# A change to a kernel

A Trainium2 kernel in Tile for eight cores. Each change is traced through the code before it is run; then its result is given, and at the end why.

## The inputs

From the reference program:

~~~python
kernel_name = 'mk_adaln_d1_jaxref_r8_888ff4'
~~~

The reference program's inputs, by name, type and shape, before any split over the cores:

~~~text
L0_attn_x: bfloat16 [1, 2048, 256]
L0_attn_rms_w: bfloat16 [256]
L0_attn_wq: bfloat16 [256, 256]
L0_attn_wk: bfloat16 [256, 64]
L0_attn_wv: bfloat16 [256, 64]
L0_attn_wo: bfloat16 [256, 256]
L0_ffn_gate_weight: bfloat16 [16, 256]
L0_ffn_e_score_correction_bias: bfloat16 [16]
L0_ffn_gate_w: bfloat16 [16, 128, 256]
L0_ffn_up_w: bfloat16 [16, 128, 256]
L0_ffn_down_w: bfloat16 [16, 256, 128]
L0_ffn_sh_gate_w: bfloat16 [256, 256]
L0_ffn_sh_up_w: bfloat16 [256, 256]
L0_ffn_sh_down_w: bfloat16 [256, 256]
L0_c: bfloat16 [1, 256]
L0_wmod: bfloat16 [256, 1536]
~~~

## The kernel

This version passes the check below.

~~~python
import ml_dtypes
import numpy as np
import concourse.bass as bass
from concourse import mybir
from concourse.libnrt import PhysicalAddress, get_dma_mask_from_physical
A = mybir.AluOpType
F = mybir.ActivationFunctionType
X = mybir.AxisListType.X
BF = mybir.dt.bfloat16
F32 = mybir.dt.float32
HF = mybir.dt.float16
AX8 = ("core_a", "core_b", "hbm")
NEG = -1e30
CFG = {'acp': ['V', 'V'], 'x2c': ['V', 'A'], 'dg': ['V', 'V'], 'h': ['V', 'A'], 'r2': ['A', 'P'], 'wdir': [(0, 0), (0, 1), (0, 2), (0, 3), (1, 0), (1, 1)], 'wpool': [(0, 6), (0, 7), (0, 8), (1, 1), (1, 2), (1, 8)]}
LAST = 1
ORDER = """
max:0 wpc rs2c modq modb gs kr pws pwsc trigA xid:1 red:0:3 xid:0 vaug red:0:1 red:0:0 score:0 gate red:0:2 qh:1:0 qh:1:1 sub:0:1 natdg sub:0:3 exp:0:1 spin:8
spin:0 sub:0:2 exp:0:3 sub:0:0 spin:3 exp:0:2 spin:2 max:1 exp:0:0 pack red:1:3 spin:14 gab packc red:1:0
spin:1 pv:0:1 gbc red:1:2 pv:0:2 trigB pv:0:3 pv:0:0 red:1:1 woG score:1 recip:0 at:0 sub:1:3 sub:1:1 exp:1:3
atr:0 sub:1:0 acp:0 exp:1:1 sub:1:2 waitA aout:0 dsh exp:1:0 pv:1:3 bn:0 pv:1:1 spin:7 exp:1:2 aggr:0 spin:17
pv:1:0 x2c:0 r2:0 pv:1:2 shw spin:16 recip:1 spin:4 table dg:0 spin:20 at:1 z2:0 h2:0:0 waitB atr:1 acp:1
spin:5 h2:0:1 aout:1 logits:0 gu:0:0 bn:1 tanh:0 rsc:0 R:0:0 gu:0:1 aggr:1 R:0:1 R:0:2 silu:0:0 vadd:1 nm:1
R:0:4 R:0:3 r2:1 gu:0:2 x2c:1 R:0:5 R:0:6 uc:0:0 gu:0:7 R:0:7 dg:1 silu:0:1 act:0:0 R:0:8 silu:0:2 R:0:9 z2:1
spin:22 uc:0:1 R:0:10 gu:0:5 h2:1:0 h2:1:1 act:0:1 R:0:11 silu:0:7 down:0:0 R:0:12 silu:0:5 logits:1 R:0:13
gu:1:5 tanh:1 uc:0:7 R:1:0 rsc:1 uc:0:2 wtr:0 gu:1:7 R:1:1 act:0:7 R:1:2 wcp:0 silu:1:5 R:1:3 R:1:4 uc:0:5
gu:0:3 R:1:5 act:0:2 silu:1:7 R:1:6 uc:1:5 R:1:7 gu:1:2 silu:0:3 R:1:8 act:0:5 R:1:9 uc:1:7 w:0 gu:0:6 R:1:10
silu:1:2 R:1:11 act:1:7 uc:0:3 gu:1:3 R:1:12 uc:1:2 R:1:13 silu:0:6 act:1:5 wtr:1 gu:1:6 silu:1:3 wcp:1 uc:0:6
act:1:2 act:1:3 gu:0:8 silu:1:6 gu:0:4 uc:1:6 act:0:6 silu:0:8 w:1 gu:1:4 act:1:6 silu:0:4 act:0:8 uc:0:4
gu:1:0 act:0:3 silu:1:4 gu:1:8 act:1:4 silu:1:0 act:0:4 wei:0:2 gu:1:1 wei:0:3 silu:1:8 wei:0:7 act:1:0
down:0:3 uc:1:8 wei:0:1 down:0:2 silu:1:1 wei:0:4 wei:0:8 down:0:1 wei:0:5 act:1:1 down:0:7 wei:0:6 down:0:4
down:0:8 down:0:5 act:1:8 down:0:6 down:1:0 wei:1:3 fin:0 wei:1:2 wei:1:7 down:1:3 wei:1:5 wei:1:6 down:1:7
wei:1:1 wei:1:4 down:1:5 down:1:2 down:1:6 wei:1:8 down:1:4 down:1:1 down:1:8 fin:1
"""
def input_shard_spec():
    return {
        "L0_ffn_gate_w": (AX8, None, None),
        "L0_ffn_up_w": (AX8, None, None),
        "L0_ffn_down_w": (AX8, None, None),
        "L0_ffn_sh_gate_w": (AX8, None),
        "L0_ffn_sh_up_w": (AX8, None),
        "L0_ffn_sh_down_w": (AX8, None),
    }
def _tables():
    d = np.arange(16)
    inv = 1.0 / 10000.0 ** (np.arange(0, 16, 2) / 16.0)
    sgn = np.where(d % 2 == 0, -1.0, 1.0)
    rope = np.zeros((8, 128, 896), np.float32)
    mask = np.zeros((8, 128, 288 + 512), np.float32)
    i = np.arange(32)[:, None]
    for c in range(8):
        pos = 256 * c - 64 + np.arange(320)
        ang = np.maximum(pos, 0)[None, :] * inv[d // 2][:, None]
        cos, sin = np.cos(ang), np.sin(ang) * sgn[:, None]
        q = np.concatenate([0.25 * cos[:, 64:], -0.25 * sin[:, 64:]], 0)
        rope[c, :, 0:256] = np.tile(q, (4, 1))
        rope[c, :, 256:576] = np.tile(cos, (8, 1))
        rope[c, :, 576:896] = np.tile(np.concatenate([sin, -sin], 0), (4, 1))
        jj = np.arange(96)[None, :]
        for v in range(3):
            ok = (jj >= i) & (jj <= i + 64)
            if c == 0 and v < 2:
                ok = ok & (jj >= 64 - 32 * v)
            mask[c, :, 96 * v : 96 * v + 96] = np.tile(np.where(ok, 0.0, NEG), (4, 1))
        j = np.arange(128)[None, :]
        for v in range(2):
            for t in range(2):
                qi = 32 * t + i
                ok = (j >= qi) & (j <= qi + 64)
                if c == 0 and v == 0:
                    ok = ok & (j >= 64)
                o = 288 + (v * 2 + t) * 128
                mask[c, :, o : o + 128] = np.tile(np.where(ok, 0.0, NEG), (4, 1))
    ident = np.eye(128, dtype=np.float32)
    onehot = np.tile(np.eye(32, dtype=np.float32), (4, 4))
    const = np.concatenate([ident, onehot], 1)
    b = ml_dtypes.bfloat16
    return rope.astype(np.float16), mask.astype(b), const.astype(b)
def kernel(tc, ins, outs):
    nc = tc.nc
    S, V, G, T, SP = nc.scalar, nc.vector, nc.gpsimd, nc.tensor, nc.sync
    x_d = ins["L0_attn_x"][0]
    out = outs[0]
    rope_np, mask_np, const_np = _tables()
    rope_d = nc.inline_tensor(rope_np, name="rope_t")
    mask_d = nc.inline_tensor(mask_np, name="mask_t")
    const_d = nc.inline_tensor(const_np, name="const_t")
    with (
        tc.sbuf_pool(name="sb", bufs=1) as sb,
        tc.sbuf_pool(name="wk", bufs=3) as wk,
        tc.psum_pool(name="ps", bufs=8) as ps,
        tc.tile_pool(name="dr", bufs=1, space=bass.MemoryType.DRAM) as dr,
    ):
        def bank(name, dt=F32):
            return ps.tile([128, 512 if dt == F32 else 1024], dt, name=name, tag="bk")
        def sbt(shape, dt, name):
            return sb.tile(shape, dt, name=name)
        warm = sbt([128, 512], BF, "warm")
        G.memset(warm[:], 0.0)
        epsln = sbt([128, 2], F32, "epsln")
        G.memset(epsln[:, 0:1], 1e-5)
        G.memset(epsln[:, 1:2], 1e-6)
        mhalf = sbt([128, 1], F32, "mhalf")
        G.memset(mhalf[:], -0.5)
        onesm = sbt([128, 128], BF, "onesm")
        G.memset(onesm[:], 1.0 / 256.0)
        xh = sbt([128, 256], BF, "xh")
        G.memset(xh[64:128, :], 0.0)
        gs8 = sbt([128, 2, 8], F32, "gs8")
        G.memset(gs8[:], NEG)
        vaug = sbt([128, 4, 4, 17], HF, "vaug")
        G.memset(vaug[:], 1.0)
        S.preload_act_table_set("natural_log_exp_and_others")
        xt = sbt([128, 2, 256], BF, "xt")
        const = sbt([128, 256], BF, "const")
        crt = sbt([128, 2], BF, "crt")
        rmt = sbt([128, 2], BF, "rmt")
        gwn = sbt([32, 128], BF, "gwn")
        wmod = sbt([128, 2, 1536], BF, "wmod")
        wm_d = ins["L0_wmod"].rearrange("(c p) n -> p c n", p=128)
        natg = sbt([128, 2, 256], BF, "natg")
        natu = sbt([128, 2, 256], BF, "natu")
        natd = sbt([128, 2, 2, 128], BF, "natd")
        nats = sbt([96, 256], BF, "nats")
        wq = sbt([128, 2, 256], BF, "wq")
        wkb = sbt([128, 2, 64], BF, "wkb")
        wvb = sbt([128, 2, 64], BF, "wvb")
        wo = sbt([128, 2, 256], BF, "wo")
        rope = sbt([128, 896], HF, "rope")
        mask = sbt([128, 800], BF, "mask")
        biasb = sbt([128, 16], BF, "biasb")
        for arm in tc.SwitchCoreId([mybir.EngineType.SP], n=128):
            rank = arm.logical % 8
            halo = (rank + 7) % 8 * 256 + 192
            SP.dma_start(out=xt[:], in_=x_d[rank * 256 : rank * 256 + 256, :].rearrange("(t p) f -> p t f", p=128))
            SP.dma_start(out=crt[:], in_=ins["L0_c"].rearrange("o (c p) -> p (o c)", p=128))
            SP.dma_start(out=xh[0:64, :], in_=x_d[halo : halo + 64, :])
            SP.dma_start(out=wmod[:, :, 0:512], in_=wm_d[:, :, 0:512])
            SP.dma_start(out=const[:], in_=const_d[:])
            SP.dma_start(out=rmt[:], in_=ins["L0_attn_rms_w"].rearrange("(c p) -> p c", p=128))
            SP.dma_start(out=wkb[:], in_=ins["L0_attn_wk"].rearrange("(c p) n -> p c n", p=128))
            SP.dma_start(out=wq[:], in_=ins["L0_attn_wq"].rearrange("(c p) n -> p c n", p=128))
            SP.dma_start(out=rope[:], in_=rope_d[rank : rank + 1].rearrange("o p w -> (o p) w"))
            SP.dma_start(out=wvb[:], in_=ins["L0_attn_wv"].rearrange("(c p) n -> p c n", p=128))
            SP.dma_start(out=natg[:], in_=ins["L0_ffn_gate_w"].rearrange("n f h -> f n h"))
            SP.dma_start(out=natu[:], in_=ins["L0_ffn_up_w"].rearrange("n f h -> f n h"))
            SP.dma_start(out=mask[:], in_=mask_d[rank : rank + 1].rearrange("o p w -> (o p) w"))
            SP.dma_start(out=wmod[:, :, 512:1536], in_=wm_d[:, :, 512:1536])
            SP.dma_start(out=gwn[:], in_=ins["L0_ffn_gate_weight"].rearrange("n (c p) -> (n c) p", p=128))
            SP.dma_start(out=nats[0:32, :], in_=ins["L0_ffn_sh_gate_w"][:])
            SP.dma_start(out=nats[32:64, :], in_=ins["L0_ffn_sh_up_w"][:])
            SP.dma_start(out=nats[64:96, :], in_=ins["L0_ffn_sh_down_w"][:])
        SP.dma_start(out=natd[:], in_=ins["L0_ffn_down_w"].rearrange("n (c p) f -> p n c f", p=128))
        SP.dma_start(out=wo[:], in_=ins["L0_attn_wo"].rearrange("(c p) n -> p c n", p=128))
        SP.dma_start(
            out=biasb[:], in_=ins["L0_ffn_e_score_correction_bias"][:].partition_broadcast(128)
        )
        ident = const[:, 0:128]
        idh = sbt([128, 128], HF, "idh")
        onehot = const[:, 128:256]
        wpkA = sbt([128, 1216], BF, "wpkA")
        wpkB = sbt([128, 512], BF, "wpkB")
        wallA = sbt([128, 8, 1216], BF, "wallA")
        wallB = sbt([128, 8, 512], BF, "wallB")
        fin = [sbt([128, 256], BF, f"fin{t}") for t in range(2)]
        every = [sbt([128, 8, 256], BF, f"every{t}") for t in range(2)]
        with tc.collective(
            replica_groups=[list(range(8))],
            shared_outs=[wallA[:], wallB[:], every[0][:], every[1][:]],
            sems=4,
        ) as cc, tc.manual_schedule(
            engines={mybir.EngineType.PE, mybir.EngineType.Activation, mybir.EngineType.DVE, mybir.EngineType.Pool}
        ):
            wps = bank("wps")
            def spin(k, n=256):
                for _ in range(k):
                    T.matmul(wps[:, 0:n], lhsT=warm[:, 0:128], rhs=warm[:, 0:n], start=True, stop=True)
            spin(12)
            ec = sbt([128, 2], F32, "ec")
            cs = sbt([128, 2], HF, "cs")
            S.activation(out=ec[:], in_=crt[:], func=F.Exp, scale=-1.0)
            S.activation(out=ec[:], in_=ec[:], func=F.Ln, bias=1.0)
            S.activation(out=ec[:], in_=ec[:], func=F.Exp, scale=-1.0)
            for c in range(2):
                S.mul(cs[:, c : c + 1], crt[:, c : c + 1], ec[:, c : c + 1])
            modp = bank("modp")
            for k, j in enumerate((0, 1, 2, 3)):
                for c in range(2):
                    T.matmul(modp[:, k : k + 1], lhsT=wmod[:, c, j * 128 : j * 128 + 128], rhs=cs[:, c : c + 1], start=c == 0, stop=c == 1)
            spin(1, 128)
            st = sbt([128, 3, 6], F32, "st")
            mv = sbt([128, 3, 2], F32, "mv")
            for k, src in enumerate((xt[:, 0, :], xt[:, 1, :], xh[:])):
                V.bn_stats(out=st[:, k, :], in_=src)
            for k in range(3):
                V.bn_aggr(out=mv[:, k, :], in_=st[:, k, :])
            rstd = sbt([128, 3], F32, "rstd")
            S.activation(out=rstd[:], in_=mv[:, :, 1], func=F.Ln, bias=epsln[:, 0:1])
            S.activation(out=rstd[:], in_=rstd[:], func=F.Exp, scale=-0.5)
            xc = sbt([128, 3, 256], HF, "xc")
            dg = sbt([128, 3, 128], HF, "dg")
            for k, src in enumerate((xt[:, 0, :], xt[:, 1, :], xh[:])):
                V.tensor_scalar(out=xc[:, k, :], in0=src, scalar1=mv[:, k, 0:1], scalar2=None, op0=A.subtract)
            for k in range(3):
                V.tensor_scalar(out=dg[:, k, :], in0=ident, scalar1=rstd[:, k : k + 1], scalar2=None, op0=A.mult)
            moda = sbt([128, 2, 2], F32, "moda")
            modr = sbt([128, 2, 2], F32, "modr")
            S.copy(out=moda[:, 0, :], in_=modp[:, 0:2])
            S.activation(out=moda[:, 1, :], in_=modp[:, 2:4], func=F.Copy, bias=1.0)
            G.tensor_tensor(out=modr[:], in0=moda[:], in1=rmt[:].unsqueeze(1).broadcast_to([128, 2, 2]), op=A.mult)
            wqA = sbt([128, 4, 2, 4, 2, 16], HF, "wqA")
            wkA = sbt([128, 2, 2, 4, 2, 16], HF, "wkA")
            wks = wkb[:].rearrange("p c (g d) -> p (c g) d", g=4)
            wkd = wkA[:].rearrange("p a c g u d -> p a u (c g) d")
            for a in range(2):
                G.tensor_copy(out=wkd[:, a, a], in_=wks)
                for e in range(2):
                    G.tensor_copy(out=wkd[:, a, 1 - a, :, e::2], in_=wks[:, :, 1 - e :: 2])
            wqs = wq[:].rearrange("p c (g r d) -> p r (c g) d", g=4, r=4)
            wqd = wqA[:].rearrange("p r c g s d -> p s r (c g) d")
            G.tensor_copy(out=wqd[:, 0], in_=wqs)
            G.tensor_copy(out=idh[:], in_=ident)
            biasp = sbt([128, 16], F32, "biasp")
            zT = [bank(f"zT{c}") for c in range(2)]
            zS = [bank(f"zS{c}") for c in range(2)]
            for z, c in ((zT, 1), (zS, 0), (zT, 0), (zS, 1)):
                if True:
                    cc_ = slice(c * 128, c * 128 + 128)
                    T.matmul(z[c][:, 64:192], lhsT=xc[:, 0, cc_], rhs=dg[:, 0, :], start=True, stop=True)
                    T.matmul(z[c][:, 192:320], lhsT=xc[:, 1, cc_], rhs=dg[:, 1, :], start=True, stop=True)
                    T.matmul(z[c][:, 0:64], lhsT=xc[:, 2, cc_], rhs=dg[:, 2, 0:64], start=True, stop=True)
            hT = sbt([128, 2, 320], HF, "hT")
            sq = sbt([128, 2, 320], BF, "sq")
            for c in range(2):
                S.activation(out=sq[:, c, :], in_=zS[c][:, 0:320], func=F.Square, scale=moda[:, 1, c : c + 1], bias=moda[:, 0, c : c + 1])
                V.tensor_scalar(out=hT[:, 1 - c, :], in0=zT[1 - c][:, 0:320], scalar1=modr[:, 1, 1 - c : 2 - c], scalar2=modr[:, 0, 1 - c : 2 - c], op0=A.mult, op1=A.add)
            V.tensor_copy(out=wqd[:, 1], in_=wqs)
            kps = [bank("kA"), bank("kB")]
            qps = [bank("q0"), bank("q1")]
            msp = bank("msp")
            def kmm(s, c):
                T.matmul(kps[s][:, 0:320], lhsT=wkA[:, s, c].rearrange("p g u d -> p (g u d)"), rhs=hT[:, c, :], start=c == 1, stop=c == 0)
            def qmm(r):
                for c in range(2):
                    T.matmul(qps[r // 2][:, (r % 2) * 256 : (r % 2) * 256 + 256], lhsT=wqA[:, r, c].rearrange("p g s d -> p (g s d)"), rhs=hT[:, c, 64:320], start=c == 0, stop=c == 1)
            spin(2)
            kmm(0, 1)
            kmm(1, 1)
            T.matmul(msp[:, 0:320], lhsT=onesm[:], rhs=sq[:, 0, :], start=True, stop=False)
            kmm(0, 0)
            T.matmul(msp[:, 0:320], lhsT=onesm[:], rhs=sq[:, 1, :], start=False, stop=True)
            kmm(1, 0)
            qmm(2)
            qmm(3)
            qmm(0)
            qmm(1)
            pw0 = bank("pw0", BF)
            for h, nat in ((0, natg), (1, natu)):
                for n in range(2):
                    for c in range(2):
                        o = 512 * h + (n * 2 + c) * 128
                        T.transpose(pw0[:, o : o + 128], nat[:, n, c * 128 : c * 128 + 128], ident)
            vps = bank("vp")
            for b in range(4):
                for c in range(2):
                    T.matmul(vps[:, 256 + b : 257 + b], lhsT=sq[:, c, 64 * b : 64 * b + 128], rhs=onesm[:, 0:1], start=c == 0, stop=c == 1)
            for b in range(4):
                for c in range(2):
                    T.matmul(vps[:, b * 64 : b * 64 + 64], lhsT=hT[:, c, 64 * b : 64 * b + 128], rhs=wvb[:, c, :], start=c == 0, stop=c == 1)
            lnms = sbt([128, 320], F32, "lnms")
            rs2 = sbt([128, 320], HF, "rs2")
            S.activation(out=lnms[:, 0:192], in_=msp[:, 0:192], func=F.Ln, bias=epsln[:, 1:2])
            S.activation(out=rs2[:, 0:192], in_=lnms[:, 0:192], func=F.Exp, scale=-0.5)
            q1s = sbt([128, 512], HF, "q1s")
            S.copy(out=q1s[:], in_=qps[1][:])
            S.activation(out=lnms[:, 192:320], in_=msp[:, 192:320], func=F.Ln, bias=epsln[:, 1:2])
            S.activation(out=rs2[:, 192:320], in_=lnms[:, 192:320], func=F.Exp, scale=-0.5)
            rs2c = sbt([128, 4], F32, "rs2c")
            def op_wpc():
                S.copy(out=wpkA[:, 0:1024], in_=pw0[:, 0:1024])
            def op_rs2c():
                S.activation(out=rs2c[:], in_=vps[:, 256:260], func=F.Ln, bias=epsln[:, 1:2])
                S.activation(out=rs2c[:], in_=rs2c[:], func=F.Exp, scale=-0.5)
            k1 = sbt([128, 320], HF, "k1")
            k2 = sbt([128, 320], HF, "k2")
            khat = sbt([128, 320], HF, "khat")
            qtab = sbt([128, 256], HF, "qtab")
            def kpart(lo, hi):
                V.tensor_tensor(out=k1[:, lo:hi], in0=kps[0][:, lo:hi], in1=rope[:, 256 + lo : 256 + hi], op=A.mult)
                V.tensor_tensor(out=k2[:, lo:hi], in0=kps[1][:, lo:hi], in1=rope[:, 576 + lo : 576 + hi], op=A.mult)
            def kadd(lo, hi):
                V.tensor_tensor(out=k1[:, lo:hi], in0=k1[:, lo:hi], in1=k2[:, lo:hi], op=A.add)
            def krms(lo, hi):
                V.tensor_tensor(out=khat[:, lo:hi], in0=k1[:, lo:hi], in1=rs2[:, lo:hi], op=A.mult)
            def qtb(t):
                V.tensor_tensor(out=qtab[:, t * 128 : t * 128 + 128], in0=rope[:, t * 128 : t * 128 + 128], in1=rs2[:, 64 + t * 128 : 192 + t * 128], op=A.mult)
            qhat = sbt([128, 8, 4, 32], HF, "qhat")
            def op_qh(t, h):
                cs_ = slice(4 * t, 4 * t + 4)
                if True:
                    srcq = (qps[0], q1s)[h]
                    V.tensor_tensor(
                        out=qhat[:, cs_, 2 * h : 2 * h + 2, :].rearrange("p c r q -> p r c q"),
                        in0=srcq[:].rearrange("p (r c q) -> p r c q", r=2, c=8)[:, :, cs_],
                        in1=qtab[:].rearrange("p (c q) -> p c q", c=8)[:, cs_].unsqueeze(1).broadcast_to([128, 2, 4, 32]),
                        op=A.mult,
                    )
            def op_vaug():
                V.tensor_tensor(
                    out=vaug[:, :, :, 0:16], in0=vps[:, 0:256].rearrange("p (b g d) -> p b g d", b=4, g=4),
                    in1=rs2c[:].unsqueeze(2).unsqueeze(3).broadcast_to([128, 4, 4, 16]), op=A.mult,
                )
            kpart(0, 192)
            kpart(192, 320)
            qtb(0)
            kadd(0, 192)
            op_qh(0, 0)
            krms(0, 192)
            op_qh(0, 1)
            def op_kr():
                kadd(192, 320)
                qtb(1)
                krms(192, 320)
            modb = sbt([128, 8], F32, "modb")
            cbp = sbt([128, 2], F32, "cbp")
            gs = sbt([128, 2, 2], F32, "gs")
            gm = sbt([128, 2, 2], F32, "gm")
            gcol = sbt([128, 2, 2], F32, "gcol")
            gch = sbt([128, 2, 2], HF, "gch")
            modc = modb[:].rearrange("p (a b) -> p a b", a=4)[:, 0::3]
            B_ = {}
            def op_modq():
                modq = bank("modq")
                for k in range(8):
                    for c in range(2):
                        T.matmul(modq[:, k : k + 1], lhsT=wmod[:, c, (4 + k) * 128 : (5 + k) * 128], rhs=cs[:, c : c + 1], start=c == 0, stop=c == 1)
                B_["modq"] = modq
            def op_modb():
                modq = B_["modq"]
                S.copy(out=modb[:], in_=modq[:, 0:8])
            def op_gs():
                G.tensor_scalar(out=cbp[:], in0=modb[:, 4:6], scalar1=1.0, scalar2=None, op0=A.add)
                G.tensor_scalar(out=gs[:], in0=modc, scalar1=0.0, scalar2=0.5, op0=A.is_ge, op1=A.subtract)
                G.tensor_scalar(out=gm[:], in0=modc, scalar1=-1.0, scalar2=0.25, op0=A.mult, op1=A.max)
                G.tensor_scalar(out=biasp[:], in0=biasb[:], scalar1=0.5, scalar2=None, op0=A.add)
            def op_gate():
                V.tensor_tensor(out=gm[:], in0=gm[:], in1=modc, op=A.max)
                V.scalar_tensor_tensor(out=gcol[:], in0=gm[:], scalar=2.0, in1=gs[:], op0=A.mult, op1=A.mult)
                G.tensor_copy(out=gch[:], in_=gcol[:])
            natdg = sbt([128, 2, 2, 128], BF, "natdg")
            def op_natdg():
              for c in range(2):
                G.tensor_scalar(out=natdg[:, :, c, :], in0=natd[:, :, c, :], scalar1=gcol[:, 1, c : c + 1], scalar2=None, op0=A.mult)
            gwT = sbt([128, 2, 16], BF, "gwT")
            wincA = []
            def op_pws():
                pws = bank("pws", BF)
                for c in range(2):
                    T.transpose(pws[:, c * 96 : c * 96 + 96], nats[0:96, c * 128 : c * 128 + 128], const[0:96, 0:96])
                T.transpose(pws[:, 256:288], gwn[:], const[0:32, 0:32])
                B_["pws"] = pws
            def op_pwsc():
                pws = B_["pws"]
                S.copy(out=wpkA[:, 1024:1216], in_=pws[:, 0:192])
                S.copy(out=gwT[:], in_=pws[:, 256:288].rearrange("p (n c) -> p c n", c=2))
            def op_trigA():
                wincA.append(cc.remote_dma_broadcast_einops(wallA[:], wpkA[:], remote_sem=cc.sems[0], repeat="R p f -> S p R f"))
            gabS = sbt([128, 512], HF, "gabS")
            gbc = gabS[:, 256:512]
            woG = sbt([128, 2, 256], HF, "woG")
            wincB = []
            def op_gab():
                B_["gab"] = gab = bank("gab")
                for k in range(4):
                    T.matmul(gab[:, k * 128 : k * 128 + 128], lhsT=gch[:, k // 2, k % 2 : k % 2 + 1].broadcast_to([128, 128]), rhs=idh[:], start=True, stop=True)
            def op_woG():
                G.tensor_tensor(out=woG[:], in0=wo[:], in1=gabS[:, 0:256].unsqueeze(1).broadcast_to([128, 2, 256]), op=A.mult)
            def op_gbc():
                S.copy(out=gabS[:], in_=B_["gab"][:])
            def op_pack():
                B_["pw1"] = pw1 = bank("pw1", BF)
                for n in range(2):
                    for c in range(2):
                        o = (n * 2 + c) * 128
                        T.transpose(pw1[:, o : o + 128], natdg[:, n, c, :], ident)
            def op_packc():
                S.copy(out=wpkB[:], in_=B_["pw1"][:, 0:512])
            def op_trigB():
                wincB.append(cc.remote_dma_broadcast_einops(wallB[:], wpkB[:], remote_sem=cc.sems[3], repeat="R p f -> S p R f"))
            def op_waitA():
                cc.wait_inc(cc.sems[0], wincA[0], acquire=[wallA[:]])
            def op_waitB():
                cc.wait_inc(cc.sems[3], wincB[0], acquire=[wallB[:]])
            def op_table():
                S.preload_act_table_set("silu_and_others")
            negm = sbt([128, 8, 4], BF, "negm")
            mb = {}
            def op_max(t):
                gg = range(4)
                mb.update({(t, g): bank(f"mx{t}{g}") for g in gg})
                for ci in range(4):
                    c32 = 4 * t + ci
                    v = min(c32, 2)
                    for g in gg:
                        rows = slice(32 * g, 32 * g + 32)
                        T.matmul(
                            mb[t, g][:, ci * 96 : ci * 96 + 96],
                            lhsT=qhat[rows, c32].rearrange("p r q -> p (r q)"),
                            rhs=khat[rows, 32 * c32 : 32 * c32 + 96],
                            start=ci == 0, stop=False, skip_group_check=True, tile_position=(32 * g, 0),
                        )
                    for g in gg:
                        rows = slice(32 * g, 32 * g + 32)
                        T.matmul(
                            mb[t, g][:, ci * 96 : ci * 96 + 96],
                            lhsT=onehot[rows, :], rhs=mask[rows, 96 * v : 96 * v + 96],
                            start=False, stop=True, skip_group_check=True, tile_position=(32 * g, 0),
                        )
            def op_red(t, g):
                V.tensor_reduce(out=negm[:, 4 * t : 4 * t + 4, g], in_=mb[t, g][:, 0:384].rearrange("p (c k) -> p c k", c=4), axis=X, op=A.max, negate=True)
            sp = {}
            def op_score(t):
                gg = range(4)
                for g in gg:
                    sp[t, g] = bank(f"sc{t}{g}")
                for cj in range(2):
                    c64 = 2 * t + cj
                    for g in gg:
                        rows = slice(32 * g, 32 * g + 32)
                        T.matmul(
                            sp[t, g][:, cj * 256 : cj * 256 + 256],
                            lhsT=khat[rows, 64 * c64 : 64 * c64 + 128],
                            rhs=qhat[rows, 2 * c64 : 2 * c64 + 2].rearrange("p u r q -> p r u q"),
                            start=cj == 0, stop=False, skip_group_check=True, tile_position=(32 * g, 0),
                        )
                    for u in range(2):
                        o = 288 + (min(c64, 1) * 2 + u) * 128
                        for g in gg:
                            rows = slice(32 * g, 32 * g + 32)
                            T.matmul(
                                sp[t, g][:, cj * 256 : cj * 256 + 256].rearrange("p (r u q) -> p u r q", u=2, q=32)[:, u],
                                lhsT=mask[rows, o : o + 128], rhs=onehot[rows, :],
                                start=False, stop=False, skip_group_check=True, tile_position=(32 * g, 0),
                            )
            pts = {}
            def op_sub(t, g):
                for cj in range(2):
                    for u in range(2):
                        c32 = 4 * t + 2 * cj + u
                        T.matmul(
                            sp[t, g][:, cj * 256 : cj * 256 + 256].rearrange("p (r u q) -> p u r q", u=2, q=32)[:, u],
                            lhsT=negm[:, c32, g : g + 1].broadcast_to([128, 128]), rhs=ident,
                            start=False, stop=True, skip_group_check=True,
                        )
            def op_exp(t, g):
                pts[t, g] = wk.tile([128, 2, 4, 64], HF, name=f"pt{g}", bufs=2)
                S.activation(out=pts[t, g][:].rearrange("p c r q -> p (c r q)"), in_=sp[t, g][:], func=F.Exp)
            x2 = {}
            pvb = {}
            def op_pv(t, g):
                if t not in pvb:
                    pvb[t] = bank(f"pv{t}")
                for r in range(4):
                    for cj in range(2):
                        T.matmul(
                            pvb[t][64 * cj : 64 * cj + 64, (g * 4 + r) * 17 : (g * 4 + r) * 17 + 17],
                            lhsT=pts[t, g][:, cj, r, :], rhs=vaug[:, 2 * t + cj, g, :],
                            start=True, stop=True, skip_group_check=True, tile_position=(0, 64 * cj),
                        )
            def two(shape, dt, name):
                return [sbt(shape, dt, f"{name}{t}") for t in range(2)]
            rden, at, aT = two([128, 16], F32, "rden"), two([128, 16, 16], HF, "at"), two([128, 2, 128], HF, "aT")
            st2, mv2, r2 = two([128, 6], F32, "st2"), two([128, 2], F32, "mv2"), two([128, 1], F32, "r2")
            nmu, x2c, dg2 = two([128, 1], F32, "nmu"), two([128, 256], HF, "x2c"), two([128, 128], HF, "dg2")
            h2T = two([128, 2, 128], HF, "h2T")
            def op_recip(t):
                V.reciprocal(out=rden[t][:], in_=pvb[t][:, 0:272].rearrange("p (h d) -> p h d", d=17)[:, :, 16])
            def op_at(t):
                pvv = pvb[t][:, 0:272].rearrange("p (h d) -> p h d", d=17)
                V.tensor_tensor(out=at[t][:], in0=pvv[:, :, 0:16], in1=rden[t][:].unsqueeze(2).broadcast_to([128, 16, 16]), op=A.mult)
            def op_atr(t):
                B_["atp", t] = atp = bank(f"atp{t}", HF)
                atf = at[t][:].rearrange("p h d -> p (h d)")
                for c in range(2):
                    T.transpose(atp[:, c * 128 : c * 128 + 128], atf[:, c * 128 : c * 128 + 128], idh[:])
            def op_acp(t):
                dst, src = aT[t][:].rearrange("p c q -> p (c q)"), B_["atp", t][:, 0:256]
                if CFG["acp"][t] == "A":
                    S.copy(out=dst, in_=src)
                else:
                    V.tensor_copy(out=dst, in_=src)
            def op_xid(t):
                x2[t] = bank(f"x2_{t}")
                if t == 1:
                    T.matmul(x2[t][:, 256:512], lhsT=warm[:, 0:128], rhs=warm[:, 0:256], start=True, stop=False, skip_group_check=True)
                T.matmul(x2[t][:, 0:256], lhsT=ident, rhs=xt[:, t, :], start=True, stop=False, skip_group_check=True)
            def op_spin(k):
                T.matmul(x2[1][:, 256:512], lhsT=warm[:, 0:128], rhs=warm[:, 0:256], start=False, stop=True, skip_group_check=True)
            def op_aout(t):
                for c in range(2):
                    T.matmul(x2[t][:, 0:256], lhsT=aT[t][:, c, :], rhs=woG[:, c, :], start=False, stop=c == 1, skip_group_check=True)
            def op_bn(t):
                V.bn_stats(out=st2[t][:], in_=x2[t][:, 0:256])
            def op_aggr(t):
                V.bn_aggr(out=mv2[t][:], in_=st2[t][:])
            def op_vadd(t):
                V.tensor_scalar(out=r2[t][:], in0=mv2[t][:, 1:2], scalar1=1e-5, scalar2=None, op0=A.add)
            def op_r2(t):
                if CFG["r2"][t] == "P":
                    G.tensor_tensor(out=r2[t][:], in0=r2[t][:], in1=mhalf[:], op=A.pow)
                else:
                    S.activation(out=r2[t][:], in_=mv2[t][:, 1:2], func=F.Ln, bias=epsln[:, 0:1])
                    S.activation(out=r2[t][:], in_=r2[t][:], func=F.Exp, scale=-0.5)
            def op_nm(t):
                V.tensor_scalar(out=nmu[t][:], in0=mv2[t][:, 0:1], scalar1=-1.0, scalar2=None, op0=A.mult)
            def op_x2c(t):
                if CFG["x2c"][t] == "A":
                    S.activation(out=x2c[t][:], in_=x2[t][:, 0:256], func=F.Identity, bias=nmu[t][:])
                else:
                    V.tensor_scalar(out=x2c[t][:], in0=x2[t][:, 0:256], scalar1=mv2[t][:, 0:1], scalar2=None, op0=A.subtract)
            def op_dg(t):
                if CFG["dg"][t] == "A":
                    S.mul(dg2[t][:], ident, r2[t][:])
                else:
                    V.tensor_scalar(out=dg2[t][:], in0=ident, scalar1=r2[t][:], scalar2=None, op0=A.mult)
            z2p = {}
            def op_z2(t):
                split = CFG["h"][t] == "A"
                z0 = bank(f"z2p{t}")
                z2p[t, 0] = z0[:, 0:128]
                z2p[t, 1] = bank(f"z2q{t}")[:, 0:128] if split else z0[:, 128:256]
                for c in range(2):
                    T.matmul(z2p[t, c], lhsT=x2c[t][:, c * 128 : c * 128 + 128], rhs=dg2[t][:], start=True, stop=True)
            def op_h2(t, c):
                if c == 1 and CFG["h"][t] == "A":
                    S.activation(out=h2T[t][:, c, :], in_=z2p[t, c], func=F.Identity, scale=cbp[:, c : c + 1], bias=modb[:, 2 + c : 3 + c])
                else:
                    V.tensor_scalar(out=h2T[t][:, c, :], in0=z2p[t, c], scalar1=cbp[:, c : c + 1], scalar2=modb[:, 2 + c : 3 + c], op0=A.mult, op1=A.add)
            wbs = sbt([128, 2, 16, 128], BF, "wbs")
            lgp = {}
            def op_logits(t):
                lgp[t] = bank(f"lgp{t}")
                for c in range(2):
                    T.matmul(lgp[t][:, 0:16], lhsT=h2T[t][:, c, :], rhs=gwT[:, c, :], start=c == 0, stop=c == 1)
            rops, wgts = {}, {}
            def op_rsc(t):
                G.tensor_scalar(out=rops[t][0][:], in0=rops[t][1][:], scalar1=0.5, scalar2=0.5, op0=A.mult, op1=A.add)
            def op_R(t, i):
                rops[t][2][i]()
            def op_tanh(t):
                def f(n, name):
                    return sbt([128, n], F32, f"{name}{t}")
                th, sc, sfc, mx, sm, g1, g2 = f(16, "th"), f(16, "sc"), f(16, "sfc"), f(8, "mx"), f(8, "sm"), f(4, "g1"), f(4, "g2")
                top, pen, msk, t4, sel, den = f(8, "top"), f(4, "pen"), f(16, "msk"), f(8, "t4"), f(16, "sel"), f(1, "den")
                wgt = sbt([128, 16], BF, f"wgt{t}")
                S.activation(out=th[:], in_=lgp[t][:, 0:16], func=F.Tanh, scale=0.5)
                wgts[t] = wgt
                pr = sfc[:].rearrange("p (g a e) -> p (g a) e", g=4, a=2)
                mxv = mx[:].rearrange("p (g a) -> p g a", a=2)
                smv = sm[:].rearrange("p (g a) -> p g a", a=2)
                g4 = gs8[:, t, 0:4]
                rops[t] = sc, th, [
                    lambda: V.scalar_tensor_tensor(out=sfc[:], in0=th[:], scalar=0.5, in1=biasp[:], op0=A.mult, op1=A.add),
                    lambda: V.tensor_tensor(out=mx[:], in0=pr[:, :, 0], in1=pr[:, :, 1], op=A.max),
                    lambda: V.tensor_tensor(out=sm[:], in0=pr[:, :, 0], in1=pr[:, :, 1], op=A.add),
                    lambda: V.tensor_tensor(out=g1[:], in0=mxv[:, :, 0], in1=mxv[:, :, 1], op=A.add),
                    lambda: V.tensor_tensor(out=g2[:], in0=smv[:, :, 0], in1=smv[:, :, 1], op=A.max),
                    lambda: V.tensor_tensor(out=g4, in0=g1[:], in1=g2[:], op=A.max),
                    lambda: V.max(out=top[:], in_=gs8[:, t, :]),
                    lambda: V.tensor_scalar(out=pen[:], in0=g4, scalar1=top[:, 1:2], scalar2=NEG, op0=A.is_lt, op1=A.mult),
                    lambda: V.tensor_tensor(
                        out=msk[:].rearrange("p (g e) -> p g e", g=4), in0=sfc[:].rearrange("p (g e) -> p g e", g=4),
                        in1=pen[:].unsqueeze(2).broadcast_to([128, 4, 4]), op=A.add,
                    ),
                    lambda: V.max(out=t4[:], in_=msk[:]),
                    lambda: V.scalar_tensor_tensor(out=sel[:], in0=msk[:], scalar=t4[:, 3:4], in1=sc[:], op0=A.is_ge, op1=A.mult, accum_out=den[:]),
                    lambda: V.tensor_scalar(out=den[:], in0=den[:], scalar1=1e-20, scalar2=None, op0=A.add),
                    lambda: V.reciprocal(out=den[:], in_=den[:]),
                    lambda: V.tensor_scalar(out=wgt[:], in0=sel[:], scalar1=den[:], scalar2=2.5, op0=A.mult, op1=A.mult),
                ]
            wscr = [dr.tile([16, 128], BF, name=f"wscr{t}") for t in range(2)]
            def op_wtr(t):
                B_["wt", t] = bank(f"wtp{t}", BF)
                T.transpose(B_["wt", t][0:16, 0:128], wgts[t][:], ident)
            def op_wcp(t):
                wT = sbt([16, 128], BF, f"wT{t}")
                V.tensor_copy(out=wT[:], in_=B_["wt", t][0:16, 0:128])
                SP.dma_start(out=wscr[t][:], in_=wT[:])
            def op_w(t):
                SP.dma_start(
                    out=wbs[:, t].rearrange("p n k -> p (n k)"),
                    in_=wscr[t][:].rearrange("n k -> (n k)").partition_broadcast(128),
                )
            def op_wb(t, q):
                B_["wb", t, q] = wb = bank(f"wb{t}{q}")
                for k in range(4):
                    e = 4 * q + k
                    T.matmul(wb[:, k * 128 : k * 128 + 128], lhsT=wgts[t][:, e : e + 1].broadcast_to([128, 128]), rhs=ident, start=True, stop=True)
            def op_wbc(t, q):
                S.copy(out=wbs[:, t, 4 * q : 4 * q + 4].rearrange("p n k -> p (n k)"), in_=B_["wb", t, q][:])
            shw = sbt([128, 2, 2, 256], BF, "shw")
            dsh = sbt([128, 2, 256], BF, "dsh")
            NP = 9
            def op_shw():
                for c in range(2):
                    G.tensor_copy(
                        out=shw[:, :, c, :].rearrange("p k (r f) -> p k r f", r=8),
                        in_=wallA[:, :, 1024 + c * 96 : 1024 + c * 96 + 64].rearrange("p r (k f) -> p k r f", k=2),
                    )
            def op_dsh():
                for e in range(2):
                    G.tensor_tensor(
                        out=dsh[:, e, :].rearrange("p (r f) -> p r f", r=8), in0=wallA[:, :, 1024 + e * 96 + 64 : 1024 + e * 96 + 96],
                        in1=gbc.rearrange("p (r f) -> p r f", r=8), op=A.mult,
                    )
            def wslice(p, kind, e, c):
                if p == 0:
                    return shw[:, kind, c, 128 * e : 128 * e + 128]
                o = kind * 512 + (e * 2 + c) * 128
                return wallA[:, p - 1, o : o + 128]
            def dslice(p, e):
                if p == 0:
                    return dsh[:, e, :]
                return wallB[:, p - 1, e * 256 : e * 256 + 256]
            act = [sbt([128, NP, 256], BF, f"act{t}") for t in range(2)]
            acw = [sbt([128, NP, 256], BF, f"acw{t}") for t in range(2)]
            gu = {}
            def op_gu(t, p):
                bk = gu[t, p] = bank(f"gu{t}{p}")
                for kind in range(2):
                    for e in range(2):
                        o = (2 * kind + e) * 128
                        for c in range(2):
                            T.matmul(bk[:, o : o + 128], lhsT=wslice(p, kind, e, c), rhs=h2T[t][:, c, :], start=c == 0, stop=c == 1)
            s_, u_ = {}, {}
            def op_silu(t, p):
                s_[t, p] = wk.tile([128, 256], BF, name="s_", bufs=6)
                S.activation(out=s_[t, p][:], in_=gu[t, p][:, 0:256], func=F.Silu)
            def op_uc(t, p):
                u_[t, p] = wk.tile([128, 256], BF, name="u_", bufs=6)
                S.copy(out=u_[t, p][:], in_=gu[t, p][:, 256:512])
            def op_act(t, p):
                if (t, p) in u_:
                    G.tensor_tensor(out=act[t][:, p, :], in0=u_[t, p][:], in1=s_[t, p][:], op=A.mult)
                else:
                    V.tensor_tensor(out=act[t][:, p, :], in0=gu[t, p][:, 256:512], in1=s_[t, p][:], op=A.mult)
            def op_wei(t, p):
                q, k = (p - 1) // 2, (2 * p - 2) % 4
                e3 = "p (e k) -> p e k"
                direct = (t, q) in CFG["wdir"] and ("wb", t, q) in B_
                if direct:
                    w = B_["wb", t, q][:, k * 128 : k * 128 + 256].rearrange(e3, e=2)
                else:
                    w = wbs[:, t, 2 * p - 2 : 2 * p, :]
                eng = G if (t, p) in CFG["wpool"] and not direct else V
                eng.tensor_tensor(out=acw[t][:, p, :].rearrange(e3, e=2), in0=act[t][:, p, :].rearrange(e3, e=2), in1=w, op=A.mult)
            def op_down(t, p):
                a = act[t] if p == 0 else acw[t]
                for e in range(2):
                    T.matmul(x2[t][:, 0:256], lhsT=a[:, p, e * 128 : e * 128 + 128], rhs=dslice(p, e), start=False, stop=e == 1, skip_group_check=True)
            incs = []
            def fin_to_rank0(t):
                S.copy(out=every[t][:, 0, :], in_=x2[t][:, 0:256])
                dst_t = out[0].rearrange("(r t p) f -> t p r f", r=8, t=2)
                for arm in tc.SwitchCoreId([mybir.EngineType.Pool, mybir.EngineType.SP], n=256):
                    pa, rank = arm.pa, arm.logical % 8
                    chip = [PhysicalAddress.from_rid_pnc(pa.rid, c, pa.node_id) for c in range(8)]
                    by_rank = {a.to_logical() % 8: a for a in chip}
                    dst = by_rank[0]
                    masks = {r: get_dma_mask_from_physical(a.phys, dst.phys) for r, a in by_rank.items()}
                    total = sum(masks[r].bit_count() for r in range(1, 8))
                    for u in (1 - LAST, LAST):
                        if rank:
                            cc.remote_dma(
                                every[u][:, rank, :], every[u][:, 0, :], remote_sem=cc.sems[1 + u],
                                pid=dst.pnc, routing_id=dst.rid, dma_engine_mask=masks[rank],
                            )
                        else:
                            cc.wait_inc(cc.sems[1 + u], total, acquire=[every[u][:]])
                            SP.dma_start(out=dst_t[u], in_=every[u][:])
            def op_fin(t):
                if t == LAST:
                    return fin_to_rank0(t)
                S.copy(out=every[t][:, 0, :], in_=x2[t][:, 0:256])
            table = {k[3:]: f for k, f in locals().items() if k.startswith("op_")}
            for item in ORDER.split():
                name, *args = item.split(":")
                if name == "flush":
                    flush()
                else:
                    table[name](*map(int, args))
~~~

## The check

Each version is built for the chip and then run in the instruction-level simulator with its race detector on. The run must end, and the outputs must be finite and agree with the reference within bounds. A version can fail by a data race, a semaphore race, a deadlock, NaN or inf, wrong values, a read of memory that it has not written, or a refusal by the build. The simulator fills memory that was never written with NaN and refuses most reads of bytes that still belong to an earlier tile. Tile gives a tile its slot at its first write; tiles of one tag take their slots in the order in which the code first writes them, while other ready work may be reordered; a deadlock over slots is found when the kernel is built.

## Change 1, to the kernel above

~~~diff
--- before.py
+++ after.py
@@ -11,25 +11,26 @@
 HF = mybir.dt.float16
 AX8 = ("core_a", "core_b", "hbm")
 NEG = -1e30
-CFG = {'acp': ['V', 'V'], 'x2c': ['V', 'A'], 'dg': ['V', 'V'], 'h': ['V', 'A'], 'r2': ['A', 'P'], 'wdir': [(0, 0), (0, 1), (0, 2), (0, 3), (1, 0), (1, 1)], 'wpool': [(0, 6), (0, 7), (0, 8), (1, 1), (1, 2), (1, 8)]}
-LAST = 1
+CFG = {'acp': ['A', 'V'], 'x2c': ['V', 'V'], 'dg': ['V', 'V'], 'h': ['V', 'A'], 'r2': ['P', 'P'], 'wdir': [(0, 1), (1, 0), (1, 2)], 'wpool': [(0, 2), (0, 3), (0, 5), (1, 2), (1, 6), (1, 7), (1, 8)]}
+LAST = 0
 ORDER = """
-max:0 wpc rs2c modq modb gs kr pws pwsc trigA xid:1 red:0:3 xid:0 vaug red:0:1 red:0:0 score:0 gate red:0:2 qh:1:0 qh:1:1 sub:0:1 natdg sub:0:3 exp:0:1 spin:8
-spin:0 sub:0:2 exp:0:3 sub:0:0 spin:3 exp:0:2 spin:2 max:1 exp:0:0 pack red:1:3 spin:14 gab packc red:1:0
-spin:1 pv:0:1 gbc red:1:2 pv:0:2 trigB pv:0:3 pv:0:0 red:1:1 woG score:1 recip:0 at:0 sub:1:3 sub:1:1 exp:1:3
-atr:0 sub:1:0 acp:0 exp:1:1 sub:1:2 waitA aout:0 dsh exp:1:0 pv:1:3 bn:0 pv:1:1 spin:7 exp:1:2 aggr:0 spin:17
-pv:1:0 x2c:0 r2:0 pv:1:2 shw spin:16 recip:1 spin:4 table dg:0 spin:20 at:1 z2:0 h2:0:0 waitB atr:1 acp:1
-spin:5 h2:0:1 aout:1 logits:0 gu:0:0 bn:1 tanh:0 rsc:0 R:0:0 gu:0:1 aggr:1 R:0:1 R:0:2 silu:0:0 vadd:1 nm:1
-R:0:4 R:0:3 r2:1 gu:0:2 x2c:1 R:0:5 R:0:6 uc:0:0 gu:0:7 R:0:7 dg:1 silu:0:1 act:0:0 R:0:8 silu:0:2 R:0:9 z2:1
-spin:22 uc:0:1 R:0:10 gu:0:5 h2:1:0 h2:1:1 act:0:1 R:0:11 silu:0:7 down:0:0 R:0:12 silu:0:5 logits:1 R:0:13
-gu:1:5 tanh:1 uc:0:7 R:1:0 rsc:1 uc:0:2 wtr:0 gu:1:7 R:1:1 act:0:7 R:1:2 wcp:0 silu:1:5 R:1:3 R:1:4 uc:0:5
-gu:0:3 R:1:5 act:0:2 silu:1:7 R:1:6 uc:1:5 R:1:7 gu:1:2 silu:0:3 R:1:8 act:0:5 R:1:9 uc:1:7 w:0 gu:0:6 R:1:10
-silu:1:2 R:1:11 act:1:7 uc:0:3 gu:1:3 R:1:12 uc:1:2 R:1:13 silu:0:6 act:1:5 wtr:1 gu:1:6 silu:1:3 wcp:1 uc:0:6
-act:1:2 act:1:3 gu:0:8 silu:1:6 gu:0:4 uc:1:6 act:0:6 silu:0:8 w:1 gu:1:4 act:1:6 silu:0:4 act:0:8 uc:0:4
-gu:1:0 act:0:3 silu:1:4 gu:1:8 act:1:4 silu:1:0 act:0:4 wei:0:2 gu:1:1 wei:0:3 silu:1:8 wei:0:7 act:1:0
-down:0:3 uc:1:8 wei:0:1 down:0:2 silu:1:1 wei:0:4 wei:0:8 down:0:1 wei:0:5 act:1:1 down:0:7 wei:0:6 down:0:4
-down:0:8 down:0:5 act:1:8 down:0:6 down:1:0 wei:1:3 fin:0 wei:1:2 wei:1:7 down:1:3 wei:1:5 wei:1:6 down:1:7
-wei:1:1 wei:1:4 down:1:5 down:1:2 down:1:6 wei:1:8 down:1:4 down:1:1 down:1:8 fin:1
+qh:1:0 rs2c max:0 qh:1:1 wpc vaug pws red:0:1 xid:1 modq pwsc red:0:0 xid:0 modb trigA red:0:2 gs score:0
+red:0:3 sub:0:2 kr sub:0:3 gate exp:0:2 sub:0:1 sub:0:0 exp:0:3 natdg pv:0:2 gab exp:0:1 pv:0:3 exp:0:0 spin:3
+pv:0:1 gbc pv:0:0 max:1 recip:0 woG at:0 spin:0 spin:15 red:1:3 spin:8 atr:0 pack red:1:1 acp:0 spin:18
+spin:23 packc red:1:2 aout:0 bn:0 trigB score:1 red:1:0 sub:1:2 aggr:0 vadd:0 sub:1:0 x2c:0 r2:0 exp:1:2
+spin:13 spin:10 spin:20 exp:1:0 sub:1:1 dg:0 sub:1:3 waitA exp:1:1 z2:0 dsh pv:1:0 h2:0:0 spin:9 exp:1:3
+pv:1:1 h2:0:1 pv:1:2 table pv:1:3 gu:0:4 shw recip:1 at:1 gu:0:3 waitB atr:1 silu:0:4 logits:0 gu:0:0 acp:1
+silu:0:3 act:0:4 tanh:0 aout:1 rsc:0 act:0:3 silu:0:0 gu:0:7 bn:1 gu:0:8 act:0:0 silu:0:7 aggr:1 R:0:0 gu:0:6
+vadd:1 act:0:7 silu:0:8 r2:1 R:0:1 x2c:1 down:0:0 uc:0:8 gu:0:5 silu:0:6 R:0:3 dg:1 act:0:8 R:0:2 uc:0:6 z2:1
+R:0:4 gu:0:2 silu:0:5 R:0:5 h2:1:0 act:0:6 h2:1:1 R:0:6 gu:0:1 uc:0:5 R:0:7 silu:0:2 R:0:8 logits:1 act:0:5
+gu:1:1 R:0:9 silu:0:1 act:0:2 tanh:1 uc:0:1 gu:1:8 R:0:10 rsc:1 R:1:0 silu:1:1 R:0:11 R:1:2 act:0:1 R:1:1
+gu:1:2 R:0:12 R:1:4 R:1:3 silu:1:8 R:0:13 R:1:5 act:1:1 wtr:0 uc:1:8 gu:1:3 wcp:0 silu:1:2 R:1:6 act:1:8 R:1:7
+gu:1:5 uc:1:2 R:1:8 silu:1:3 R:1:9 act:1:2 gu:1:4 R:1:10 silu:1:5 R:1:11 uc:1:3 w:0 gu:1:7 act:1:5 silu:1:4
+act:1:3 R:1:12 gu:1:6 uc:1:4 R:1:13 silu:1:7 act:1:4 wb:1:2 silu:1:6 act:1:7 wb:1:3 wei:1:5 wb:1:1 wbc:1:3
+gu:1:0 act:1:6 wbc:1:1 wei:1:6 down:1:5 wei:1:7 wb:1:0 silu:1:0 wei:1:4 down:1:6 wei:1:8 wei:1:3 uc:1:0
+down:1:7 wei:1:1 down:1:4 act:1:0 down:1:3 wei:1:2 down:1:1 down:1:2 wei:0:1 wei:0:5 down:1:0 wei:0:4 down:1:8
+wei:0:7 wei:0:6 wei:0:2 down:0:4 wei:0:8 fin:1 down:0:5 down:0:8 wei:0:3 down:0:2 down:0:1 down:0:7 down:0:3
+down:0:6 fin:0
 """
 def input_shard_spec():
     return {
~~~

### Trace

1. Hunks, in order.
- `CFG`: `acp[0]` goes to ScalarE, `x2c[1]` to VectorE and `r2[0]` to GpSimd. `wdir` and `wpool` change, which picks the engine and the weight source in `op_wei`.
- `LAST = 0`: `fin:1` only copies, and `fin:0` runs the send to rank 0. This touches `every`, `cc.sems[1]` and `cc.sems[2]`.
- `ORDER`: rewritten. It alters the program order on PE, ACT, DVE and Pool, the PSUM tag `bk` (8 slots), the `s_`/`u_` slots, and which optional ops run. `nm:1`, `wtr:1`, `wcp:1` and `w:1` disappear; `vadd:0`, `wb:1:*`, `wbc:1:1` and `wbc:1:3` appear.

2. `acp[0]='A'`: `S.copy(out=dst, in_=src)` reads the fp16 bank `atp0` and writes SBUF `aT[0]`. The Trainium skill's PSUM page lets ScalarE read PSUM in any dtype at element alignment. `atr:0` precedes `acp:0`, which precedes `aout:0`. This closes.

3. `r2[0]='P'`: who makes the variance plus epsilon in `r2[0]`? The list has `aggr:0 vadd:0 sub:1:0 x2c:0 r2:0`, so `op_vadd(0)` writes `r2[0]` before Pool raises it to `mhalf`. For tile 1 the list gives `aggr:1`, `vadd:1`, `r2:1`. Both operands are in SBUF, so Pool may read them. `dg:0` and `dg:1` follow. This closes.

4. `x2c[1]='V'`: the branch uses `mv2[t][:, 0:1]` and never `nmu`, so dropping `nm:1` leaves no reader without a writer.

5. `LAST = 0`: `fin:1` copies `x2[1]` to `every[1][:, 0, :]`. `fin:0` then copies tile 0 and loops `for u in (1 - LAST, LAST)`, that is 1 then 0. Semaphore `1 + u` is 2 then 1, and sender and waiter use the same index. Both slices `every[u][:, 0, :]` have been written by then. `down:0:6` and `down:1:8` precede their `fin`. No issue here.

6. Weights of tile 1. `wei:1:5` and `wei:1:6` have q = 2, in `wdir`, with `wb:1:2` before them: direct on V. `wei:1:1` and `wei:1:2` have q = 0, in `wdir`, after `wb:1:0`: direct, so the `wpool` entry (1, 2) does not send a PSUM read to Pool. `wei:1:7` and `wei:1:8` have q = 3 and read `wbs`, written by `wbc:1:3`. `wei:1:3` and `wei:1:4` have q = 1 and read what `wbc:1:1` wrote. `R:1:13`, which writes `wgts[1]`, precedes `wb:1:2`. For tile 0 no `wb` runs, so all `wei:0:*` read `wbs` from `w:0`, which follows `wtr:0` and `wcp:0`. Every source is written.

7. Now the start of `ORDER`. The list once had `kr` before `qh:1:0`; it now begins `qh:1:0 rs2c max:0 qh:1:1`, with `kr` on the second line. Does `op_qh(1, 0)` need anything from `op_kr`? The op takes `cs_ = slice(4 * t, 4 * t + 4)`, so t = 1 gives chunks 4 to 7. Its second input is `qtab[:].rearrange("p (c q) -> p c q", c=8)[:, cs_]`. With 256 columns and c = 8, each chunk is 32 columns, so chunks 4 to 7 are `qtab[:, 128:256]`.

8. Who writes `qtab[:, 128:256]`? Only `qtb(t)` writes `qtab`, at `t * 128 : t * 128 + 128`. Its calls are `qtb(0)` before the list, which fills columns 0 to 127, and `qtb(1)` inside `op_kr`, which fills 128 to 255:
`kadd(192, 320)`, `qtb(1)`, `krms(192, 320)`.
No memset covers `qtab`; it comes from `sbt([128, 256], HF, "qtab")` with no fill. The pool `sb` has `bufs=1` and the tile has its own name.

9. Could the scheduler put `qtb(1)` first? Both instructions are on V, and DVE is among the engines of `tc.manual_schedule`, so the traced order stands. Dependencies are tracked from accesses in traced order: the later write in `kr` becomes a write after read and must wait for `qh:1:0`. It cannot serve as its producer. `qh:1:0` and `qh:1:1` both multiply half of the query values by bytes nothing has written. This is certain on each core.

10. Consequence: `qhat` for chunks 4 to 7 becomes NaN with the NaN fill. `max:0` uses only chunks 0 to 3, so it is clean. `max:1` and `score:1` read chunks 4 to 7 and would carry the NaN onward. The first illegal event is the DVE read itself, before any matmul of the list that uses those chunks.

11. Does the early `max:0` read unwritten `khat` too? Its last chunk is c32 = 3, reading columns 96 to 191; `krms(0, 192)` has filled 0 to 191. `score:0` ends at 64 + 128 = 192. Both close. `max:1` and `score:1` follow `kr`.

12. PSUM slots early on. After `qh:1:0`, `pw0` and `vps` are live; `max:0` makes 6; `wpc` and `vaug` free two, leaving 4. With `pws`, `x2[1]`, `modq` and `x2[0]` coming and `red` ops going, the count at `score:0` is the undrained `mx03`, two `x2` banks and four scores: 7. At `max:1` it is two `x2`, `pv0` and four: 7. At `score:1` it is two `x2`, `mx10` and four: 7. No shortage against 8 in this part.

13. Other order checks. `modb` precedes `gs`, which precedes `gate`; `natdg` and `gab` follow `gate`. `table` follows the last `exp:1:3`, and no `Ln` or `Exp` comes after it. `R:0:3` before `R:0:2` needs only `mx` from `R:0:1`; `R:1:4` before `R:1:3` needs only `sm`. Each `uc` present precedes its `act`. `waitB` precedes every `down` with p > 0. These close.

14. Weighing. One fault is found and it is independent of timing: `qh:1:0` reads `qtab[:, 128:256]` ahead of its sole writer, `qtb(1)` in `op_kr`. NaN further along is its consequence and would be the alternative label. The forecast is a failure by a read of memory that has never been written.

Verdict before the run: it reads memory that it has not written, or goes out of bounds (chance of passing: 2 in 100).

### Result

The version read memory that it had not written, or went out of bounds.

~~~text
concourse.bass_interp.WorkerFailure: Worker process crashed during simulation: 1 (exit code 1), 2 (exit code 1), 3 (exit code 1), 4 (exit code 1), 5 (exit code 1), 6 (exit code 1), 7 (exit code 1), 8 (exit code 1)
Worker 1 raised RuntimeError: Attempt to read data for sbuf tensor qtab_2607 (id: 58) accessed memory that's uninitialized
(The other workers' errors are in this exception's `raised`, and on stderr.)
~~~

## Trying a fix

Step 8 found it: the message's `qtab` (qtab_2607) is read by `qh:1:0` in columns 128 to 255 before `qtb(1)` inside `kr` writes them. The rewritten `ORDER` caused it. `kr` must come first; moving it leaves the new order of the other items intact.

~~~diff
--- before.py
+++ after.py
@@ -15,6 +15,6 @@
 LAST = 0
 ORDER = """
-qh:1:0 rs2c max:0 qh:1:1 wpc vaug pws red:0:1 xid:1 modq pwsc red:0:0 xid:0 modb trigA red:0:2 gs score:0
-red:0:3 sub:0:2 kr sub:0:3 gate exp:0:2 sub:0:1 sub:0:0 exp:0:3 natdg pv:0:2 gab exp:0:1 pv:0:3 exp:0:0 spin:3
+kr qh:1:0 rs2c max:0 qh:1:1 wpc vaug pws red:0:1 xid:1 modq pwsc red:0:0 xid:0 modb trigA red:0:2 gs score:0
+red:0:3 sub:0:2 sub:0:3 gate exp:0:2 sub:0:1 sub:0:0 exp:0:3 natdg pv:0:2 gab exp:0:1 pv:0:3 exp:0:0 spin:3
 pv:0:1 gbc pv:0:0 max:1 recip:0 woG at:0 spin:0 spin:15 red:1:3 spin:8 atr:0 pack red:1:1 acp:0 spin:18
 spin:23 packc red:1:2 aout:0 bn:0 trigB score:1 red:1:0 sub:1:2 aggr:0 vadd:0 sub:1:0 x2c:0 r2:0 exp:1:2
~~~

`kr` needs only `k1`, `k2`, `rope` and `rs2`, all written before the list, so both `qh` items now read a full `qtab`. It opens no PSUM bank. A recount of tag `bk` peaks at 7 of 8, and each `wei`, `down` and `fin` follows its sources. The remaining risk is a second fault that the early crash hid in the later schedule or the send to rank 0. Chance of passing: 93 in 100.

The patched version passed the check.

The run confirms that with `kr` ahead of both `qh` items the program completes with values within bounds, in the simulator only, since the patched version was not run on a chip. The patch cures the fault. It gives up the change's placing of `qh:1:0` and `qh:1:1` ahead of `kr`; `kadd` and `krms` also come first, though the two items need only `qtb(1)`. No other hunk was tested alone.

## Why change 1 failed

A write traced after a read can only be made to wait for that read; it cannot supply it. Dependencies are taken from the traced order, and `tc.manual_schedule` keeps that order on VectorE. Before the change, `kr` stood ahead of both readers in `ORDER`, and nothing else protected them. A chip would be harmed: the code multiplies half of the query values by whatever SBUF held, in place of the rotary factors times `rs2`.

The trace in hindsight. The forecast was right, and steps 7 to 9 decided it. The result settles that the read itself stops the run before any NaN spreads. The patched version's pass agrees with steps 2 to 6 and 13 in the simulator, since it keeps those lines, though it tests none of them alone. The bank counts of step 12 hold for the patched version too, since only `kr` moved and `kr` opens no bank.

To carry over. When a change reorders a list of named operations, look inside each one for every tile slice it writes: here `op_kr` also filled the half of `qtab` that `op_qh` with t = 1 needs, so it has to stay ahead of it.
